# A change to a kernel

A Trainium2 kernel in raw Bass. Each change is traced through the code before it is run; then its result is given, and at the end why.

## The inputs

From the reference program:

~~~python
kernel_name = 'mk_seq_preln_d1_jaxref_r8_be3f04'
_drawn_inputs = setup_inputs
def setup_inputs(seed: int=0):
    np.random.seed(seed)
    _w = jnp.asarray
    def _L0_attn_setup():
        import jax, jax.numpy as jnp
        import numpy as np
        D_INNER, DT_RANK, D_STATE = (256, 64, 16)
        B_SZ, L = (2, 128)
        key = jax.random.key(seed)
        ks = jax.random.split(key, 4)
        x = jax.random.normal(ks[0], (B_SZ, L, D_INNER), dtype=jnp.float32)
        W_xproj = jax.random.normal(ks[1], (DT_RANK + 2 * D_STATE, D_INNER), dtype=jnp.float32) * (1.0 / np.sqrt(D_INNER))
        W_dt = jax.random.normal(ks[2], (D_INNER, DT_RANK), dtype=jnp.float32) * (1.0 / np.sqrt(DT_RANK))
        b_dt = jax.random.normal(ks[3], (D_INNER,), dtype=jnp.float32) * 0.01
        A_log = jnp.log(jnp.broadcast_to(jnp.arange(1, D_STATE + 1, dtype=jnp.float32), (D_INNER, D_STATE)))
        D = jnp.ones((D_INNER,), dtype=jnp.float32)
        return {'x': x, 'W_xproj': W_xproj, 'W_dt': W_dt, 'b_dt': b_dt, 'A_log': A_log, 'D': D}
    _L0_attn_in = _L0_attn_setup()
    def _L0_ffn_setup():
        import jax, jax.numpy as jnp
        import numpy as np
        B, S, D_IN, D_OUT, E = (4, 128, 256, 256, 32)
        MASK_DENSITY = 0.3
        THRESH = 0.5
        key = jax.random.key(seed)
        k_x, k_w, k_m, k_r = jax.random.split(key, 4)
        x = jax.random.normal(k_x, (B, S, D_IN), dtype=jnp.float32)
        bound = np.sqrt(1.0 / D_IN) * np.sqrt(3.0)
        weight = jax.random.uniform(k_w, (D_OUT, D_IN), minval=-bound, maxval=bound, dtype=jnp.float32)
        scale = jnp.ones((D_OUT,), dtype=jnp.float32)
        expert_masks = (jax.random.uniform(k_m, (E, D_OUT, D_IN)) < MASK_DENSITY).astype(jnp.float32)
        router_w = 0.01 * jax.random.normal(k_r, (E, D_IN), dtype=jnp.float32)
        return {'x': x, 'weight': weight, 'scale': scale, 'expert_masks': expert_masks, 'router_w': router_w}
    _L0_ffn_in = _L0_ffn_setup()
    _d = {'L0_attn_x': _L0_attn_in['x'], 'L0_attn_W_xproj': _L0_attn_in['W_xproj'], 'L0_attn_W_dt': _L0_attn_in['W_dt'], 'L0_attn_b_dt': _L0_attn_in['b_dt'], 'L0_attn_A_log': _L0_attn_in['A_log'], 'L0_attn_D': _L0_attn_in['D'], 'L0_ffn_weight': _L0_ffn_in['weight'], 'L0_ffn_scale': _L0_ffn_in['scale'], 'L0_ffn_expert_masks': _L0_ffn_in['expert_masks'], 'L0_ffn_router_w': _L0_ffn_in['router_w']}
    _x0 = _d['L0_attn_x']
    _d['L0_attn_x'] = jax.random.normal(jax.random.fold_in(jax.random.key(seed), 1), (2, 1024, 256), dtype=_x0.dtype)
    del _x0
    return _d
def setup_inputs(seed=0):
    import zlib
    import numpy as np
    out = dict(_drawn_inputs(seed))
    spreads = {'L0_attn_D': (1.0, 0.2), 'L0_ffn_scale': (1.0, 0.2)}
    factors = {'L0_attn_b_dt': 8.0}
    for name, (base, spread) in spreads.items():
        noise = np.random.default_rng([zlib.crc32(name.encode()), seed]).standard_normal(out[name].shape)
        drawn = base * np.exp(spread * noise) if base else spread * noise
        out[name] = jnp.asarray(drawn.astype(out[name].dtype))
    for name, factor in factors.items():
        out[name] = (out[name] * factor).astype(out[name].dtype)
    return out
~~~

## The kernel

This version passes the check below. Parts that the changes do not touch are left out, as marked.

~~~python
import concourse.bass as bass
from concourse import mybir
from contextlib import ExitStack
P = 128
B, L, D = 2, 1024, 256
R, N = 64, 16
E = 32
T = B * L
TB = T // P
LB = L // P
DH = D // P
HC = 512
LH = L // HC
M = 64
TILES = 64
SLOTS = TILES * M
BLOCKS = SLOTS // P
QUADS = TILES // 4
LOADS = QUADS // 2
ROW = 2 * D + 2
RING = 4
POOL_STATES = (2, 5, 8, 11, 14)
GROUPS = B * DH
TURNS = GROUPS * N
MASK_FROM = N + 4
SPAN = 2 * D + 2 - D
SKIP = 2 * T
EPS = 1e-5
C_ID, C_TRI, C_ONE, C_RE, C_TILE, C_GO, C_TOK, C_END = 0, 128, 256, 384, 416, 480, 992, 1008
def selective_scan_then_routed_ternary_ffn(nc, x, w_xproj, w_dt, b_dt, a_log, d_skip,
                                           weight, scale, masks, router_w, consts, out):
    fp32, fp16, bf16 = mybir.dt.float32, mybir.dt.float16, mybir.dt.bfloat16
    i32 = mybir.dt.int32
    ALU, ACT, AX = mybir.AluOpType, mybir.ActivationFunctionType, mybir.AxisListType
    xs = nc.dram_tensor("sorted_tokens", (SLOTS, ROW), fp32, kind="Internal").ap()
    bc_rows = nc.dram_tensor("bc_rows", (B, 2 * N, L), fp32, kind="Internal").ap()
    ctx = ExitStack()
    with ctx:
        def sb(name, shape, dt=fp32):
            return ctx.enter_context(nc.sbuf_tensor(name, shape, dt))
        def sem(name):
            return ctx.enter_context(nc.semaphore(name))
        cst = sb("cst", [P, C_END])
        ident = cst[:, C_ID:C_ID + P]
        ident16 = sb("ident16", [P, P], fp16)
# ... lines 46 to 52 left out
        rows = sb("rows", [P, TB, ROW])
# ... lines 54 to 63 left out
        scale_bc = sb("scale_bc", [P, D])
# ... lines 65 to 84 left out
        xs_sb = sb("xs_sb", [P, 4, 4, ROW])
# ... lines 86 to 92 left out
        wT = sb("wT", [P, E, DH, D], fp16)
        flat = "p a l -> p (a l)"
        before = prod[:, :, :].rearrange(flat)
# ... lines 96 to 104 left out
        after = dA[:, :, :].rearrange(flat)
# ... lines 106 to 108 left out
        xsT = xn[:, :, :].rearrange("p t d -> p (t d)")[:, 0:2 * 2 * 4 * 3 * M // 2].bitcast(fp16).rearrange(
            "p (j b q t) -> p j b q t", j=2, b=2, q=4)
        xsT_tiles = xsT.rearrange("p j b q (s t) -> p j (b q) s t", t=M)
        y_sb = cb[:, 0:2, :].rearrange("p j (q t d) -> p (j q) t d", t=2, d=D)
# ... lines 113 to 124 left out
        no_token = sb("no_token", [P, 8])
        to_token = sb("to_token", [P, 8], i32)
        zero = wT[:, E - 4:E, :, :].rearrange("p e h o -> p (e h o)").bitcast(fp32)[:, 0:ROW]
        bank = ctx.enter_context(nc.psum_tensor("bank", [P, 8, HC], fp32))
# ... lines 129 to 191 left out
        s_wm = sem("expert_weights_ready")
        s_wmp = sem("expert_weights_ready_from_gpsimd")
# ... lines 194 to 204 left out
        s_diffs = sem("scaled_diff_ready")
        s_tcol = sem("tile_experts_in_a_column")
        s_trow = sem("tile_experts_in_a_row")
        s_ex = sem("exp_ready")
        s_oh = sem("onehot_ready")
        s_inblk = sem("ranks_in_expert_ready")
        s_rank = sem("ranks_ready")
        s_pos = sem("positions_ready")
        s_te = sem("tile_experts_ready")
        s_scat = sem("scattered")
        s_xs = [sem(f"sorted_loaded{j}") for j in range(4)]
        s_xs0 = sem("first_quad_loaded")
        s_tps = sem("quad_transposed")
        s_tsb = sem("quad_evacuated")
        s_mm = sem("quad_multiplied")
        s_none = sem("no_token_found")
        s_to = sem("to_token_ready")
        s_ysb = sem("tiles_scaled")
        s_fin = sem("block_finished")
        s_out = [sem(f"quad_sent{f}") for f in range(4)]
        s_pad = sem("padding_zeroed")
        s_topw = sem("softmax_weights_ready")
        x_v = x.rearrange("b (t p) d -> p b t d", p=P)
        out_v = out.rearrange("b l d -> (b l) d")
        EARLY, LATE = 3, 4
        lanes = slice(R, 96)
        PROMPT = 2
        LAG = 3
        POOLED = TB - 4
        Q4 = TB // 4
        x1_bank = (2, 3, 4, 5, 5, 2, 3, 0)
        logit_bank = (6, 7)
        upto_bank, rank_bank, te_bank = 6, 4, 5
        sign_ps = bank[:, 1, :]
        diff, cand = ([bank[:, logit_bank[half], n * LB * E:(n + 1) * LB * E].rearrange("p (t e) -> p t e", e=E)
                       for half in range(B)] for n in range(2))
        where = bank[:, rank_bank, :].rearrange("p (t e) -> p t e", e=E)
        cnt, ntile = (bank[:, logit_bank[1], LB * E + n * E:LB * E + (n + 1) * E].bitcast(i32) for n in range(2))
        pos_f = bank[:, logit_bank[1], LB * E + 2 * E:LB * E + 2 * E + TB]
        pool_turns = [k for k in range(TURNS) if k % N in POOL_STATES]
        of_pool = [sum(1 for p in pool_turns if p < k) for k in range(TURNS + 1)]
        of_dve = [k - of_pool[k] for k in range(TURNS + 1)]
        masks_done = MASK_FROM + E
        def b_buffer(k):
            half = of_pool[k] % 2
            if k < masks_done:
                return yT[:, 1, half, :]
            return mask_sb[:, 2 * half:2 * half + 2, :, :].rearrange("p j h i -> p (j h i)")
        ROUTER_AT, CENTRE_AT, SIGNS_AT = MASK_FROM, MASK_FROM + 2, MASK_FROM + 4
        LOGITS_AT = {2 * N + 8 + t: t for t in range(LB)}
        HALF_LOGITS_AT = {3 * N + 8 + t: t for t in range(LB)}
        SOFT_AT = {1: 2, 4: 3, 11: 4, 13: 5, 15: 6, 17: 7}
        DELTA_AT = {2: 2, 5: 3, 12: 4, 14: 5, 16: 6, 18: 7}
        COPY_AT = {k + 1: m for k, m in DELTA_AT.items()}
        PROJECT_AT = {7: 0, 9: 1}
        HIGH_AT = {8: 0, 10: 1}
        MIDDLE_AT = {11: 0, 13: 1}
# ... lines 262 to 264 left out
        def _(sp):
            for q in range(4):
                sp.dma_start(x_sb[:, 4 * q:4 * q + 4, :], x_v[:, q // 2, 4 * (q % 2):4 * (q % 2) + 4, :]).then_inc(s_x[q], 16)
            sp.dma_start(w_nat[:, :, :], weight.rearrange("(h p) i -> p h i", p=P)).then_inc(s_late, 16)
            sp.dma_start(rw_nat[:, :], router_w).then_inc(s_late, 16)
            sp.dma_start(dsk[:, :], d_skip.rearrange("(h p) -> p h", p=P),
                         allow_slow_non_contiguous=True).then_inc(s_late, 16)
            sp.dma_start(scale_bc[:, :], scale.partition_broadcast(P)).then_inc(s_late, 16)
            def write_bc(b):
                sp.wait_ge(s_low, LH * (b + 1))
                sp.dma_start(bc_rows[b, :, :], xd[lanes, :]).then_inc(s_dump, 16)
            def load_c(k):
                b, n = k // (DH * N), k % N
                if k >= RING:
                    sp.wait_ge(s_prod, k - RING + 1)
                if k % (DH * N) == 0:
                    sp.wait_ge(s_dump, 16 * (b + 1))
                sp.dma_start(cb[:, k % RING, :], bc_rows[b, N + n, :].partition_broadcast(P)).then_inc(s_c[k % RING], 16)
            def load_b(i):
                k = pool_turns[i]
                b, n = k // (DH * N), k % N
                if i >= 2:
                    sp.wait_ge(s_scan, pool_turns[i - 2] + 1)
                if k >= masks_done:
                    sp.wait_ge(s_mps, E - 2 + 2 * (i % 2))
                sp.dma_start(b_buffer(k), bc_rows[b, n, :].partition_broadcast(P)).then_inc(s_bload[i % 2], 16)
            def write_zeros(blk):
                sp.dma_start(xs[blk * P:(blk + 1) * P, :], zero).then_inc(s_zeroed, 16)
            write_bc(0)
            load_c(0)
            load_c(1)
            if pool_turns:
                sp.wait_ge(s_xnps, 2 * DH * LH)
                load_b(0)
            load_c(2)
            load_c(3)
            if pool_turns:
                load_b(1)
            sp.wait_ge(s_zero, 1)
            for k in range(TURNS):
                for i in range(2, len(pool_turns)):
                    if k == max(pool_turns[i - 2], masks_done - 2 + 2 * (i % 2) if pool_turns[i] >= masks_done else 0):
                        load_b(i)
                if k + RING < TURNS - 1:
                    load_c(k + RING)
                if k < N:
                    write_zeros(2 * k)
                    write_zeros(2 * k + 1)
                if k == N - 4:
                    write_bc(1)
            xs_v = xs.rearrange("(g t p) c -> g p t c", t=4, p=P)
            sp.wait_ge(s_scat, 16 * TB)
            for g in range(LOADS):
                if g >= 4:
                    sp.wait_ge(s_tps, 2 * g - 6)
                    sp.wait_ge(s_fin, 4 * g - 12)
                if g == 0:
                    sp.dma_start(xs_sb[:, 0, 0:2, :], xs_v[0, :, 0:2, :]).then_inc(s_xs0, 16)
                    sp.dma_start(xs_sb[:, 0, 2:4, :], xs_v[0, :, 2:4, :]).then_inc(s_xs[0], 16)
                else:
                    sp.dma_start(xs_sb[:, g % 4, :, :], xs_v[g]).then_inc(s_xs[g % 4], 16)
        @block.gpsimd
        def _(pool):
            pool.memset(zero, 0.0).then_inc(s_zero, 1)
            pool.wait_ge(s_late, 16 * LATE)
            pool.wait_ge(s_cst, 16)
            pool.tensor_scalar(w_neg[:, :, :], w_nat[:, :, :], -0.25, None, ALU.is_lt).then_inc(s_sign, 1)
            pool.tensor_scalar(w_pos[:, :, :], w_nat[:, :, :], 0.25, None, ALU.is_gt).then_inc(s_sign, 1)
            pool.wait_ge(s_sign, 2)
            pool.tensor_tensor(w_nat[:, :, :], w_pos[:, :, :], w_neg[:, :, :], ALU.subtract).then_inc(s_wq, 1)
            for dh in range(DH):
                pool.tensor_scalar(diag_d[:, dh, :], ident, dsk[:, dh:dh + 1], None, ALU.mult).then_inc(s_diag, 1)
            pool.wait_ge(s_rstd, 2)
            for t in range(POOLED, TB):
                pool.tensor_scalar(xn[:, t, :], x_sb[:, t, :], mv[:, t, 0:1], rstd[:, t:t + 1],
                                   ALU.subtract, ALU.mult).then_inc(s_xnpool, 1)
            def bx(k):
                i, b, dh = of_pool[k], k // (DH * N), k // N % DH
                pool.wait_ge(s_bload[i % 2], 16 * (i // 2 + 1))
                pool.wait_ge(s_u, 2 if k < N else 4 if k < 2 * N else 8)
                pool.tensor_tensor(b_buffer(k), b_buffer(k), u[:, dh, b * L:(b + 1) * L], ALU.mult).then_inc(s_gbx, 1)
            def product(k):
                j = k % RING
                pool.wait_ge(s_c[j], 16 * (k // RING + 1))
                pool.wait_ge(s_scan, k + 1)
                if k >= RING:
                    pool.wait_ge(s_sum, k - 3)
                pool.tensor_tensor(prod[:, j, :], h[:, j, :], cb[:, j, :], ALU.mult).then_inc(s_prod, 1)
            def bc_subtract_high(c):
                pool.wait_ge(s_bchi, c + 1)
                pool.tensor_tensor(bc_rest[lanes, c, :], xd[lanes, c * HC:(c + 1) * HC], bc3[lanes, L + c * HC:L + (c + 1) * HC],
                                   ALU.subtract).then_inc(s_rest, 1)
                pool.wait_ge(s_rest, c + 1)
            def bc_subtract_middle(c):
                pool.wait_ge(s_bcmid, c + 1)
                pool.tensor_tensor(bc_low[lanes, c, :], bc_rest[lanes, c, :], bc_mid[lanes, c, :], ALU.subtract).then_inc(s_bclow, 1)
                pool.wait_ge(s_bclow, c + 1)
# ... lines 362 to 375 left out
            pool.tensor_tensor(mine, mine, wqT[:, :, :].rearrange("p h o -> p (h o)").unsqueeze(1).to_broadcast([P, 8, DH * D]),
                               ALU.mult).then_inc(s_wmp, 1)
            for q in range(Q4 // 2):
                pool.wait_ge(s_hi, q + 1)
# ... lines 380 to 382 left out
            pool.wait_ge(s_zeroed, 16 * BLOCKS)
            for t in range(TB):
                if t == 0 or t == PROMPT:
                    pool.wait_ge(s_pos, 1 if t == 0 else 2)
                if t % LB == 0:
                    pool.wait_ge(s_topw, t // LB + 1)
                if t >= LB and t % 4 == 0:
                    pool.wait_ge(s_lov, t // 4 - Q4 // 2 + 1)
                pool.indirect_dma_start(xs, bass.IndirectOffsetOnAxis(ap=pos[:, t:t + 1], axis=0),
                                        rows[:, t, :], None).then_inc(s_scat, 16)
            pool.memset(xsT_tiles[:, :, :, 1, :].rearrange("p j a t -> p (j a) t"), 0.0).then_inc(s_pad, 1)
            for q in range(QUADS):
                f = q % 4
                for blk in range(2):
                    pool.wait_ge(s_fin, q * 2 + (blk + 1))
                    pool.indirect_dma_start(out_v, bass.IndirectOffsetOnAxis(ap=to_token[:, 2 * f + blk:2 * f + blk + 1], axis=0),
                                            y_sb[:, f, blk, :], None, bounds_check=T - 1, oob_is_err=False).then_inc(s_out[f], 16)
            for f in range(4):
                pool.wait_ge(s_out[f], 32 * (QUADS // 4))
        @block.scalar
        def _(act):
# ... lines 404 to 406 left out
            act.dma_start(bdt[:, :], b_dt.rearrange("(h p) -> p h", p=P),
                          allow_slow_non_contiguous=True).then_inc(s_early, 16)
            act.dma_start(alog[:, :, :], a_log.rearrange("(h p) n -> p h n", p=P)).then_inc(s_alog, 16)
            act.preload_act_table_set("natural_log_exp_and_others")
            def rstd_guess(n, blocks):
                act.wait_ge(s_ve, n)
                act.activation(lnv[:, blocks], ve[:, blocks], ACT.Ln).then_inc(s_lnv, 1)
                act.wait_ge(s_lnv, n)
                act.activation(r0[:, blocks], lnv[:, blocks], ACT.Exp, scale=-0.5).then_inc(s_r0, 1)
            def xnT_out(b, q, src):
                act.wait_ge(s_xnps, DH * LH * b + q + 1)
                dh, c = q % DH, q // DH
                act.activation(xnT[:, dh, b * L + c * HC:b * L + (c + 1) * HC], src, ACT.Copy).then_inc(s_xnsb, 1)
            def low_out(b, c, src):
                act.wait_ge(s_xd, LH * b + c + 1)
                if b:
                    act.wait_ge(s_z, DH * LH)
                    act.wait_ge(s_bc3, LH)
                    act.wait_ge(s_dump, 16)
                act.activation(xd[:, c * HC:(c + 1) * HC], src[0:96, :], ACT.Copy).then_inc(s_low, 1)
            def soft_part(m, src):
                dh = m // 2 % DH
                bias = bdt[:, dh:dh + 1]
# ... lines 430 to 434 left out
                act.activation(zb[:, m % 4, :], src, ACT.Identity, bias=bias)
                act.activation(soft[:, m % 4, :], src, ACT.Abs, bias=bias).then_inc(s_abs, 1)
                act.wait_ge(s_abs, m + 1)
                act.activation(soft[:, m % 4, :], soft[:, m % 4, :], ACT.Exp, scale=-1.0).then_inc(s_exp, 1)
                act.wait_ge(s_exp, m + 1)
                act.activation(soft[:, m % 4, :] if m < 2 else delta_ps, soft[:, m % 4, :], ACT.Ln, bias=1.0).then_inc(s_soft, 1)
            def delta_out(m):
                dh, c = m // 2 % DH, m % 2
                cols = slice(m // 4 * L + c * HC, m // 4 * L + (c + 1) * HC)
                act.wait_ge(s_u, m + 1)
                act.activation(delta[:, dh, cols], delta_ps, ACT.Copy).then_inc(s_dsb, 1)
            def bc_move(c, part):
                src = (bc_mid, bc_low)[part]
                act.activation(bc3[32 * part:32 * part + 32, L + c * HC:L + (c + 1) * HC], src[lanes, c, :],
                               ACT.Copy).then_inc(s_bc3, 1)
            rstd_guess(1, slice(0, LB))
            wd_ps, wx_ps = bank[0:R, 6, 0:D], bank[:, 6, D:D + DH * 96]
# ... lines 452 to 465 left out
            def load_mask(e):
                act.dma_start(mask_sb[:, e % 4, :, :], masks[e:e + 1, :, :].rearrange("e (h p) i -> p (e h) i", p=P)
                              ).then_inc(s_mask[e % 4], 16)
            def mask_out(e):
                act.wait_ge(s_mps, e + 1)
                if e + 4 < E:
                    load_mask(e + 4)
                if e == E - 4:
                    act.wait_ge(s_zeroed, 16 * BLOCKS)
                act.activation(wT[:, e, :, :].rearrange("p h o -> p (h o)"), mask_ps, ACT.Copy).then_inc(s_wt, 1)
            def decay(k):
                b, dh, n = k // (DH * N), k // N % DH, k % N
                if k in pool_turns:
                    to = b_ps[k % 2]
                    if k >= 2:
                        act.wait_ge(s_scan, k - 1)
                else:
                    to = dA[:, k % RING, :]
                    if k >= RING:
                        act.wait_ge(s_scan, k - 3)
                act.activation(to, delta[:, dh, b * L:(b + 1) * L], ACT.Exp, scale=a_neg[:, dh, n:n + 1]).then_inc(s_da, 1)
            def y_out(g, c=None):
                act.wait_ge(s_sum, N * (g + 1) if c is None else TURNS + c)
                cols = slice(0, L) if c is None else slice(c * HC, (c + 1) * HC)
                act.activation(yT[:, g // DH, g % DH, cols], yacc[:, cols], ACT.Copy).then_inc(s_yT, 1)
# ... lines 491 to 531 left out
            act.activation(tri_bf[:, :], cst[:, C_TRI:C_TRI + P], ACT.Copy).then_inc(s_cast, 1)
            act.activation(ones_bf[:, :], cst[:, C_ONE:C_ONE + P], ACT.Copy).then_inc(s_cast, 1)
            def x1_out(r):
                act.wait_ge(s_yps, r + 1)
                act.activation(x1[:, 2 * r:2 * r + 2, :], bank[:, x1_bank[r], :].rearrange("p (t d) -> p t d", d=D),
                               ACT.Copy).then_inc(s_x1, 1)
            def apply(t):
                act.activation(xn[:, t, :], x1[:, t, :], ACT.Identity, scale=rstd[:, t:t + 1],
                               bias=shift[:, t:t + 1]).then_inc(s_xn2, 1)
            def high_part(q):
                act.activation(high_low[:, 4 * q:4 * q + 4, 0:D], xn[:, 4 * q:4 * q + 4, :], ACT.Copy).then_inc(s_hi, 1)
            def exp_of(half):
                t = slice(half * LB, (half + 1) * LB)
                act.wait_ge(s_diffs, half + 1)
                act.activation(ex[:, t, :], ex[:, t, :], ACT.Exp).then_inc(s_ex, 1)
# ... lines 547 to 579 left out
            act.wait_ge(s_xn2v, 4)
            high_part(3)
            def quad_out(q, j, head=False):
                act.wait_ge(s_tps, q + 1)
                if not head:
                    act.wait_ge(s_mm, q - 1)
                act.activation(xsT_tiles[:, j, :, 0::2, :], bank[:, j, :].bitcast(fp16).rearrange("p (a s t) -> p a s t", s=2, t=M),
                               ACT.Copy).then_inc(s_tsb, 1)
            act.wait_ge(s_pad, 1)
            quad_out(0, 0, head=True)
            quad_out(1, 1, head=True)
            with act.Fori(1, QUADS // 2) as i:
                for j in range(2):
                    quad_out(i * 2 + j, j)
        @block.vector
        def _(dve):
            step = [0]
            def then_next(ins):
                step[0] += 1
                ins.then_inc(s_dve, 1)
                dve.wait_ge(s_dve, step[0])
            def norm_stats(blocks, src=x_sb, between=None):
                for t in range(blocks.start, blocks.stop):
                    if x_wait and t % 4 == 0:
                        dve.wait_ge(s_x[t // 4], 16)
                    last = dve.bn_stats(st[:, t, :], src[:, t, :])
# ... lines 606 to 610 left out
                then_next(last)
                dve.tensor_scalar(ve[:, blocks], mv[:, blocks, 1], EPS, None, ALU.add).then_inc(s_ve, 1)
                if between is not None:
                    between(1)
            def norm_apply(n, blocks, done, src=x_sb, apply=None):
                dve.wait_ge(s_r0, n)
                then_next(dve.tensor_tensor(rr[:, blocks], r0[:, blocks], r0[:, blocks], ALU.mult))
                then_next(dve.tensor_tensor(rt[:, blocks], rr[:, blocks], ve[:, blocks], ALU.mult))
                then_next(dve.tensor_scalar(rr[:, blocks], rt[:, blocks], -0.5, 1.5, ALU.mult, ALU.add))
                dve.tensor_tensor(rstd[:, blocks], rr[:, blocks], r0[:, blocks], ALU.mult).then_inc(s_rstd, 1)
                dve.wait_ge(s_rstd, n)
                for t in range(blocks.start, blocks.stop if apply is None else apply):
                    dve.tensor_scalar(xn[:, t, :], src[:, t, :], mv[:, t, 0:1], rstd[:, t:t + 1],
                                      ALU.subtract, ALU.mult).then_inc(done, 1)
            def bc_parts():
                half = [slice(c * HC, (c + 1) * HC) for c in range(LH)]
# ... lines 627 to 631 left out
                for n, one in enumerate(steps):
                    for c in range(LH):
                        if n:
                            dve.wait_ge(s_dve, step[0] - 1)
                        else:
                            dve.wait_ge(s_low, c + 1)
                        one(c).then_inc(s_dve, 1)
                        step[0] += 1
                for c in range(LH):
                    dve.wait_ge(s_dve, step[0] - 1 + c)
                    dve.tensor_copy(bc3[32:64, half[c]], bc_low[lanes, c, :]).then_inc(s_bc3, 1)
            def bc_high(c):
                dve.wait_ge(s_low, LH + c + 1)
                dve.tensor_copy(bc3[lanes, L + c * HC:L + (c + 1) * HC], xd[lanes, c * HC:(c + 1) * HC]).then_inc(s_bchi, 1)
            def bc_middle(c):
                dve.wait_ge(s_rest, c + 1)
                dve.tensor_copy(bc_mid[lanes, c, :], bc_rest[lanes, c, :]).then_inc(s_bcmid, 1)
            def delta_u(m):
                b, dh, c = m // 4, m // 2 % DH, m % 2
                cols = slice(b * L + c * HC, b * L + (c + 1) * HC)
                dve.wait_ge(s_soft, m + 1)
                to = delta[:, dh, cols] if m < 2 else delta_ps
                dve.scalar_tensor_tensor(to, zb[:, m % 4, :], 0.0, soft[:, m % 4, :] if m < 2 else to, ALU.max, ALU.add).then_inc(s_delta, 1)
                dve.wait_ge(s_delta, m + 1)
                dve.tensor_tensor(u[:, dh, cols], to, xnT[:, dh, cols], ALU.mult).then_inc(s_u, 1)
# ... lines 657 to 717 left out
            def rstd_and_shift(half):
                blocks = slice(half * LB, half * LB + LB)
                dve.wait_ge(s_r0, half + 3)
                then_next(dve.tensor_tensor(rr[:, blocks], r0[:, blocks], r0[:, blocks], ALU.mult))
                then_next(dve.tensor_tensor(rt[:, blocks], rr[:, blocks], ve[:, blocks], ALU.mult))
                then_next(dve.tensor_scalar(rr[:, blocks], rt[:, blocks], -0.5, 1.5, ALU.mult, ALU.add))
                dve.tensor_tensor(rstd[:, blocks], rr[:, blocks], r0[:, blocks], ALU.mult).then_inc(s_rstd, 1)
                dve.wait_ge(s_rstd, half + 3)
                dve.scalar_tensor_tensor(shift[:, blocks], mv[:, blocks, 0], -1.0, rstd[:, blocks],
                                         ALU.mult, ALU.mult).then_inc(s_shift, 1)
            from_end = cst[:, C_RE:C_RE + E].unsqueeze(1).to_broadcast([P, LB, E])
            def largest(half):
                t = slice(half * LB, (half + 1) * LB)
                dve.wait_ge(s_logit, half + 1)
                then_next(dve.tensor_reduce(mx[:, t], diff[half], AX.X, ALU.max))
                dve.tensor_tensor(diff[half], diff[half], mx[:, t].unsqueeze(2).to_broadcast([P, LB, E]), ALU.subtract).then_inc(s_diff, 1)
            def one_hot(half):
                t = slice(half * LB, (half + 1) * LB)
                dve.wait_ge(s_diff, half + 1)
                then_next(dve.scalar_tensor_tensor(cand[half], diff[half], 0.0, from_end, ALU.is_equal, ALU.mult))
                then_next(dve.tensor_reduce(first[:, t], cand[half], AX.X, ALU.max))
                dve.tensor_tensor(oh[:, t, :], cand[half], first[:, t].unsqueeze(2).to_broadcast([P, LB, E]), ALU.is_equal).then_inc(s_oh, 1)
            def scaled(half):
                t = slice(half * LB, (half + 1) * LB)
                dve.tensor_tensor(ex[:, t, :], diff[half], rstd[:, t].unsqueeze(2).to_broadcast([P, LB, E]),
                                  ALU.mult).then_inc(s_diffs, 1)
            def weights(half):
                t = slice(half * LB, (half + 1) * LB)
                dve.wait_ge(s_ex, half + 1)
                then_next(dve.tensor_reduce(se[:, t], ex[:, t, :], AX.X, ALU.add))
                dve.reciprocal(top_w[:, t], se[:, t])
                dve.tensor_copy(token[:, t], cst[:, C_TOK + half * LB:C_TOK + (half + 1) * LB]).then_inc(s_topw, 1)
# ... lines 750 to 784 left out
            then_next(dve.tensor_scalar(past, incl[0:TILES, :], cst[0:TILES, C_TOK:C_TOK + 1], None, ALU.is_lt))
            dve.tensor_reduce(te_f, past, AX.X, ALU.add).then_inc(s_tcol, 1)
            dve.wait_ge(s_trow, 1)
            dve.tensor_scalar(te[:, :], bank[0:1, te_bank, 0:TILES], float(E - 1), None, ALU.min).then_inc(s_te, 1)
            dve.wait_ge(s_wt, E)
            dve.wait_ge(s_w2, 4)
            dve.wait_ge(s_wps, 5)
            for e in range(0, E - 8, 8):
                eight = wT[:, e:e + 8, :, :].rearrange("p e h o -> p e (h o)")
                dve.tensor_tensor(eight, eight, sign_ps.unsqueeze(1).to_broadcast([P, 8, DH * D]), ALU.mult).then_inc(s_wm, 1)
            def finish(q, s, times, sent=None):
                f, rows_of = s % 4, xs_sb[:, s // 2, 2 * (s % 2):2 * (s % 2) + 2, :]
                here = slice(2 * f, 2 * f + 2)
                dve.wait_ge(s_xs0 if s == 0 and sent is None else s_xs[s // 2], times)
                if sent is not None:
                    dve.wait_ge(s_out[f], sent)
                dve.tensor_scalar(no_token[:, here], rows_of[:, :, SPAN - 1], 0.0, float(SKIP), ALU.is_equal, ALU.mult).then_inc(s_none, 1)
                dve.wait_ge(s_mm, q + 1)
                dve.tensor_tensor(y_sb[:, f, :, :], bank[:, 2 + f, :].rearrange("p (t d) -> p t d", t=2),
                                  scale_bc[:, :].unsqueeze(1).to_broadcast([P, 2, D]), ALU.mult).then_inc(s_ysb, 1)
                dve.wait_ge(s_none, q + 1)
                dve.scalar_tensor_tensor(to_token[:, here], no_token[:, here], -1.0, rows_of[:, :, SPAN - 1],
                                         ALU.add, ALU.add).then_inc(s_to, 1)
                dve.wait_ge(s_ysb, q + 1)
                dve.wait_ge(s_to, q + 1)
                for blk in range(2):
                    dve.scalar_tensor_tensor(y_sb[:, f, blk, :], y_sb[:, f, blk, :], rows_of[:, blk, SPAN - 2:SPAN - 1],
                                             rows_of[:, blk, SPAN:SPAN + D], ALU.mult, ALU.add).then_inc(s_fin, 1)
            for s in range(8):
                finish(s, s, 16, sent=32 if s >= 4 else None)
            with dve.Fori(1, QUADS // 8) as i:
                for s in range(8):
                    finish(i * 8 + s, s, i * 16 + 16, sent=i * 64 + 32 * (s // 4))
        @block.tensor
        def _(pe):
            wd_ps, wx_ps = bank[0:R, 6, 0:D], bank[:, 6, D:D + DH * 96]
            pe.wait_ge(s_cst, 16)
            pe.wait_ge(s_early, 16 * EARLY)
# ... lines 823 to 826 left out
            mm.then_inc(s_wps, 1)
            def turn_xn(b, q, dst):
                dh, c = q % DH, q // DH
                for t in range(4):
                    blk = b * LB + 4 * c + t
                    if blk < POOLED:
                        pe.wait_ge(s_xn, blk + 1)
                    else:
                        pe.wait_ge(s_xnpool, blk - POOLED + 1)
                    mm = pe.transpose(dst[:, t * P:(t + 1) * P], xn[:, blk, dh * P:(dh + 1) * P], ident)
                mm.then_inc(s_xnps, 1)
            def project(b, c, dst):
                cols = slice(b * L + c * HC, b * L + (c + 1) * HC)
                pe.wait_ge(s_xnsb, DH * LH * b + DH * (c + 1))
                for dh in range(DH):
                    mm = pe.matmul(dst[0:96, :], wxT[:, dh, :], xnT[:, dh, cols], start=(dh == 0), stop=(dh == DH - 1))
                mm.then_inc(s_xd, 1)
            def delta_in(m, dst):
                b, dh, c = m // 4, m // 2 % DH, m % 2
                pe.wait_ge(s_low, LH * b + c + 1)
                pe.matmul(dst, wdT[:, dh * P:(dh + 1) * P], xd[0:R, c * HC:(c + 1) * HC], start=True, stop=True).then_inc(s_z, 1)
            for q in range(DH * LH):
                turn_xn(0, q, bank[:, q, :])
# ... lines 850 to 855 left out
            def prepare(k):
                if k in SOFT_AT:
                    m = SOFT_AT[k]
                    pe.wait_ge(s_abs, m)
                    pe.wait_ge(s_low, LH if m < 4 else B * LH)
                    delta_in(m, w_ps)
                if k in PROJECT_AT:
                    c = PROJECT_AT[k]
                    pe.wait_ge(s_abs, 4)
                    pe.wait_ge(s_low, LH + c)
                    project(1, c, w_ps)
# ... lines 867 to 869 left out
            def b_rows(k):
                b, n = k // (DH * N), k % N
                if k >= 2:
                    pe.wait_ge(s_scan, k - 1)
                for c in range(LH):
                    cols = slice(b * L + c * HC, b * L + (c + 1) * HC)
                    mm = pe.matmul(b_ps[k % 2][:, c * HC:(c + 1) * HC], pick[:, n:n + 1].to_broadcast([96, P]),
                                   bc3[:, cols], start=True, stop=True)
                mm.then_inc(s_bready, 1)
            def turn_signs(dst):
                for ic in range(DH):
                    for oc in range(DH):
                        mm = pe.transpose(dst[:, ic * D + oc * P:ic * D + (oc + 1) * P],
                                          w_nat[:, oc, ic * P:(ic + 1) * P], ident)
                mm.then_inc(s_wps, 1)
            def turn_mask(e, j, times):
                pe.wait_ge(s_mask[j], times)
                pe.wait_ge(s_wt, e)
                for ic in range(DH):
                    for oc in range(DH):
                        mm = pe.transpose(mask_ps[:, ic * D + oc * P:ic * D + (oc + 1) * P],
                                          mask_upper[:, j, oc, ic * P:(ic + 1) * P], ident_bf[:, :])
                mm.then_inc(s_mps, 1)
            def skip_and_residual(g, t):
                b, dh = g // DH, g % DH
                cols = yacc[:, t * P:(t + 1) * P]
                pe.matmul(cols, diag_d[:, dh, :], xnT[:, dh, b * L + t * P:b * L + (t + 1) * P],
                          start=False, stop=False, skip_group_check=True)
                pe.matmul(cols, x_sb[:, b * LB + t, dh * P:(dh + 1) * P], ident,
                          start=False, stop=False, skip_group_check=True)
            def sums(k, j, first=False, last=False, apart=False):
                if k < TURNS - 1:
                    pe.wait_ge(s_prod, k + 1)
                for c in range(LH):
                    if k == TURNS - 1:
                        pe.wait_ge(s_last, c + 1)
                    mm = pe.matmul(yacc[:, c * HC:(c + 1) * HC], ident, prod[:, j, c * HC:(c + 1) * HC],
                                   start=first, stop=last, skip_group_check=True)
                    if apart and c == 0:
                        mm.then_inc(s_sum, 1)
                mm.then_inc(s_sum, 1)
# ... lines 911 to 919 left out
            def logits(half, t, dh, first):
                return pe.matmul(bank[:, logit_bank[half], t * E:(t + 1) * E], yT[:, half, dh, t * P:(t + 1) * P],
                                 rw_mid[:, dh, :], start=first, stop=(dh == DH - 1), skip_group_check=True)
            def last_c_row():
                k = TURNS - 1
                pe.wait_ge(s_scan, k)
                for c in range(LH):
                    cols = slice(L + c * HC, L + (c + 1) * HC)
                    mm = pe.matmul(b_ps[(k + 1) % 2][:, c * HC:(c + 1) * HC], pick[:, N + k % N:N + k % N + 1].to_broadcast([96, P]),
                                   bc3[:, cols], start=True, stop=True)
                mm.then_inc(s_crow, 1)
# ... lines 931 to 977 left out
            def turn_x1(r):
                for t in range(2):
                    for dh in range(DH):
                        blk = 2 * r + t
                        mm = pe.transpose(bank[:, x1_bank[r], t * D + dh * P:t * D + (dh + 1) * P],
                                          yT[:, blk // LB, dh, (blk % LB) * P:(blk % LB + 1) * P], ident)
                mm.then_inc(s_yps, 1)
# ... lines 985 to 999 left out
            for r in range(4, 8):
                turn_x1(r)
            def keep_clock(n, dst):
                for _ in range(n):
                    pe.matmul(dst, ident16[:, :], wqT[:, :, :].rearrange("p h o -> p (h o)"), start=True, stop=True)
            pe.wait_ge(s_oh, 2)
            pe.wait_ge(s_cast, 3)
            oh_f = oh[:, :, :].rearrange("p t e -> p (t e)")
            pe.matmul(bank[:, upto_bank, :].rearrange("p (e t) -> p e t", e=E), ones_bf[:, :], oh[:, :, :].rearrange("p t e -> p e t"),
                      start=True, stop=True)
            pe.matmul(bank[:, rank_bank, :], tri_bf[:, :], oh_f, start=True, stop=True).then_inc(s_rank, 1)
            turn_signs(sign_ps)
            pe.wait_ge(s_x1, 8)
            pe.wait_ge(s_tcol, 1)
            pe.matmul(bank[0:1, te_bank, 0:TILES], te_f, ident[0:TILES, 0:TILES], start=True, stop=True).then_inc(s_trow, 1)
            pe.wait_ge(s_te, 1)
            pe.wait_ge(s_scat, 16 * TB)
            keep_clock(8, bank[:, 5, :])
            pe.wait_ge(s_wm, E // 8 - 1)
            pe.wait_ge(s_wmp, 1)
            def turn(q, s, times, head=False):
                j = s % 2
                pe.wait_ge(s_xs0 if s == 0 and head else s_xs[s // 2], times)
                if not head:
                    pe.wait_ge(s_tsb, q - 1)
                tps = bank[:, j, :].bitcast(fp16)
                parts = xs_sb[:, s // 2, 2 * (s % 2):2 * (s % 2) + 2, 0:D].bitcast(fp16)
                for blk in range(2):
                    for part in range(4):
                        at = (4 * blk + part) * P
                        mm = pe.transpose(tps[:, at:at + P], parts[:, blk, part * P:(part + 1) * P], ident16[:, :])
                mm.then_inc(s_tps, 1)
            def experts_of(q):
                _, experts = nc.values_load_multi_w_load_instructions(
                    te[0:1, bass.ds(q * 4, 4)], engines=[mybir.EngineType.PE], min_val=0, max_val=E - 1,
                    skip_runtime_bounds_check_because="VectorE takes the minimum with E - 1, and a count is not negative")
                return experts
            def multiply(q, f, experts, head=False):
                pe.wait_ge(s_tsb, q + 1)
                if not head:
                    pe.wait_ge(s_ysb, q - 3)
                for tile in range(4):
                    blk, odd = tile // 2, tile % 2
                    for part in range(4):
                        mm = pe.matmul(bank[:, 2 + f, blk * D:(blk + 1) * D],
                                       xsT[:, f % 2, blk, part, odd * M:odd * M + P],
                                       wT[:, bass.ds(experts[tile], 1), part % 2, :].rearrange("p e o -> p (e o)"),
                                       start=(odd == 0 and part == 0), stop=(odd == 1 and part == 3))
                mm.then_inc(s_mm, 1)
            experts = [experts_of(q) for q in range(2)]
            for s in range(8):
                turn(s, s, 16, head=(s < 2))
                if s:
                    multiply(s - 1, (s - 1) % 4, experts[(s - 1) % 2], head=(s < 5))
                    experts[(s - 1) % 2] = experts_of(s + 1)
            with pe.Fori(1, QUADS // 8) as i:
                for s in range(8):
                    turn(i * 8 + s, s, i * 16 + 16)
                    multiply(i * 8 + (s - 1), (s - 1) % 4, experts_of(i * 8 + (s - 1)))
            multiply(QUADS - 1, 3, experts_of(QUADS - 1))
_INS = ['L0_attn_x', 'L0_attn_W_xproj', 'L0_attn_W_dt', 'L0_attn_b_dt', 'L0_attn_A_log', 'L0_attn_D',
        'L0_ffn_weight', 'L0_ffn_scale', 'L0_ffn_expert_masks', 'L0_ffn_router_w']
def _constants():
    import numpy as np
    c = np.zeros((P, C_END), np.float32)
    c[:, C_ID:C_ID + P] = np.eye(P)
    c[:, C_TRI:C_TRI + P] = np.triu(np.ones((P, P)), 1) - 1
    c[:, C_ONE:C_ONE + P] = 1.0
    c[:, C_RE:C_RE + E] = E - np.arange(E)
    c[:, C_TILE:C_TILE + TILES] = np.arange(TILES)
    c[:, C_GO:C_GO + E * TB] = np.arange(E * TB) % TB > 0
    c[:, C_TOK:C_TOK + TB] = 1 + np.arange(P)[:, None] + P * np.arange(TB)
    return c
def kernel(**inputs):
# ... lines 1074 to 1079 left out
    for name in _INS + ["constants"]:
        a = _constants() if name == "constants" else _np.ascontiguousarray(inputs[name])
        arrays[f"in_{name}_dram"] = a
        args.append(nc.dram_tensor(f"in_{name}_dram", a.shape, _mybir.dt.from_np(a.dtype), kind="ExternalInput").ap())
    args.append(nc.dram_tensor("out_0_dram", (B, L, D), _mybir.dt.float32, kind="ExternalOutput").ap())
# ... lines 1085 to 1088 left out
~~~

## The check

Each version is built for the chip and then run in the instruction-level simulator with its race detector on. The run must end, and the outputs must be finite and agree with the reference within bounds. A version can fail by a data race, a semaphore race, a deadlock, NaN or inf, wrong values, a read of memory that it has not written, or a refusal by the build. The simulator fills memory that was never written with NaN and refuses most reads of bytes that still belong to an earlier tile. The race detector takes semaphore waits and drains, with what follows from them, as order. Queue order serves between TensorE's matmuls and transposes, except in the row-tile case below; on another engine it does not order a compute instruction's write after an earlier compute instruction's read, whatever the distance. It also counts as data races, when nothing orders them, two engines on one PSUM bank and 32-partition quadrant, reads included; two matmuls from different row tiles of one tiling mode into one bank and quadrant; and two Pool instructions in which different Q7 cores both read or both write the same 16 partitions, the cores being counted from each operand's start partition. A wait on an engine's compute instruction covers its earlier compute instructions. Most reads of SBUF or PSUM bytes last written under another tensor's name are refused, padding included.

## Change 1, to the kernel above

~~~diff
--- before.py
+++ after.py
@@ -211,9 +211,13 @@
         s_rank = sem("ranks_ready")
         s_pos = sem("positions_ready")
         s_te = sem("tile_experts_ready")
-        s_scat = sem("scattered")
+        s_scat0 = sem("early_blocks_scattered")
+        s_scat = sem("late_blocks_scattered")
         s_xs = [sem(f"sorted_loaded{j}") for j in range(4)]
-        s_xs0 = sem("first_quad_loaded")
+        s_xs0 = [sem(f"first_quad_block_loaded{n}") for n in range(2)]
+        s_tps0 = sem("first_block_transposed")
+        s_tsb0 = sem("first_block_evacuated")
+        s_mm0 = sem("first_block_multiplied")
         s_tps = sem("quad_transposed")
         s_tsb = sem("quad_evacuated")
         s_mm = sem("quad_multiplied")
@@ -231,11 +235,13 @@
         PROMPT = 2
         LAG = 3
         POOLED = TB - 4
+        NEARLY = TB - 2
         Q4 = TB // 4
         x1_bank = (2, 3, 4, 5, 5, 2, 3, 0)
         logit_bank = (6, 7)
         upto_bank, rank_bank, te_bank = 6, 4, 5
         sign_ps = bank[:, 1, :]
+        first_tps, first_y = bank[:, 6, 0:D].bitcast(fp16), bank[:, 7, 0:D]
         diff, cand = ([bank[:, logit_bank[half], n * LB * E:(n + 1) * LB * E].rearrange("p (t e) -> p t e", e=E)
                        for half in range(B)] for n in range(2))
         where = bank[:, rank_bank, :].rearrange("p (t e) -> p t e", e=E)
@@ -313,13 +319,15 @@
                 if k == N - 4:
                     write_bc(1)
             xs_v = xs.rearrange("(g t p) c -> g p t c", t=4, p=P)
-            sp.wait_ge(s_scat, 16 * TB)
+            sp.wait_ge(s_scat0, 16 * NEARLY)
+            sp.wait_ge(s_scat, 16 * (TB - NEARLY))
             for g in range(LOADS):
                 if g >= 4:
                     sp.wait_ge(s_tps, 2 * g - 6)
                     sp.wait_ge(s_fin, 4 * g - 12)
                 if g == 0:
-                    sp.dma_start(xs_sb[:, 0, 0:2, :], xs_v[0, :, 0:2, :]).then_inc(s_xs0, 16)
+                    for n in range(2):
+                        sp.dma_start(xs_sb[:, 0, n:n + 1, :], xs_v[0, :, n:n + 1, :]).then_inc(s_xs0[n], 16)
                     sp.dma_start(xs_sb[:, 0, 2:4, :], xs_v[0, :, 2:4, :]).then_inc(s_xs[0], 16)
                 else:
                     sp.dma_start(xs_sb[:, g % 4, :, :], xs_v[g]).then_inc(s_xs[g % 4], 16)
@@ -389,7 +397,7 @@
                 if t >= LB and t % 4 == 0:
                     pool.wait_ge(s_lov, t // 4 - Q4 // 2 + 1)
                 pool.indirect_dma_start(xs, bass.IndirectOffsetOnAxis(ap=pos[:, t:t + 1], axis=0),
-                                        rows[:, t, :], None).then_inc(s_scat, 16)
+                                        rows[:, t, :], None).then_inc(s_scat0 if t < NEARLY else s_scat, 16)
             pool.memset(xsT_tiles[:, :, :, 1, :].rearrange("p j a t -> p (j a) t"), 0.0).then_inc(s_pad, 1)
             for q in range(QUADS):
                 f = q % 4
@@ -586,7 +594,15 @@
                 act.activation(xsT_tiles[:, j, :, 0::2, :], bank[:, j, :].bitcast(fp16).rearrange("p (a s t) -> p a s t", s=2, t=M),
                                ACT.Copy).then_inc(s_tsb, 1)
             act.wait_ge(s_pad, 1)
-            quad_out(0, 0, head=True)
+            for blk in range(2):
+                if blk == 0:
+                    act.wait_ge(s_tps0, 1)
+                    src, done = first_tps, s_tsb0
+                else:
+                    act.wait_ge(s_tps, 1)
+                    src, done = bank[:, 0, :].bitcast(fp16)[:, 4 * P:8 * P], s_tsb
+                act.activation(xsT_tiles[:, 0, 4 * blk:4 * blk + 4, 0::2, :], src.rearrange("p (a s t) -> p a s t", s=2, t=M),
+                               ACT.Copy).then_inc(done, 1)
             quad_out(1, 1, head=True)
             with act.Fori(1, QUADS // 2) as i:
                 for j in range(2):
@@ -795,7 +811,7 @@
             def finish(q, s, times, sent=None):
                 f, rows_of = s % 4, xs_sb[:, s // 2, 2 * (s % 2):2 * (s % 2) + 2, :]
                 here = slice(2 * f, 2 * f + 2)
-                dve.wait_ge(s_xs0 if s == 0 and sent is None else s_xs[s // 2], times)
+                dve.wait_ge(s_xs[s // 2], times)
                 if sent is not None:
                     dve.wait_ge(s_out[f], sent)
                 dve.tensor_scalar(no_token[:, here], rows_of[:, :, SPAN - 1], 0.0, float(SKIP), ALU.is_equal, ALU.mult).then_inc(s_none, 1)
@@ -810,7 +826,31 @@
                 for blk in range(2):
                     dve.scalar_tensor_tensor(y_sb[:, f, blk, :], y_sb[:, f, blk, :], rows_of[:, blk, SPAN - 2:SPAN - 1],
                                              rows_of[:, blk, SPAN:SPAN + D], ALU.mult, ALU.add).then_inc(s_fin, 1)
-            for s in range(8):
+            def finish_first():
+                for blk in range(2):
+                    one, here = xs_sb[:, 0, blk, :], slice(blk, blk + 1)
+                    dve.wait_ge(s_xs0[blk], 16)
+                    no = dve.tensor_scalar(no_token[:, here], one[:, SPAN - 1:SPAN], 0.0, float(SKIP), ALU.is_equal, ALU.mult)
+                    if blk == 0:
+                        then_next(no)
+                        dve.wait_ge(s_mm0, 1)
+                    else:
+                        no.then_inc(s_none, 1)
+                        dve.wait_ge(s_mm, 1)
+                        dve.wait_ge(s_none, 1)
+                    y = dve.tensor_tensor(y_sb[:, 0, blk, :], first_y if blk == 0 else bank[:, 2, D:2 * D], scale_bc[:, :], ALU.mult)
+                    to = dve.scalar_tensor_tensor(to_token[:, here], no_token[:, here], -1.0, one[:, SPAN - 1:SPAN], ALU.add, ALU.add)
+                    if blk == 0:
+                        then_next(to)
+                    else:
+                        y.then_inc(s_ysb, 1)
+                        to.then_inc(s_to, 1)
+                        dve.wait_ge(s_ysb, 1)
+                        dve.wait_ge(s_to, 1)
+                    dve.scalar_tensor_tensor(y_sb[:, 0, blk, :], y_sb[:, 0, blk, :], one[:, SPAN - 2:SPAN - 1],
+                                             one[:, SPAN:SPAN + D], ALU.mult, ALU.add).then_inc(s_fin, 1)
+            finish_first()
+            for s in range(1, 8):
                 finish(s, s, 16, sent=32 if s >= 4 else None)
             with dve.Fori(1, QUADS // 8) as i:
                 for s in range(8):
@@ -1013,13 +1053,11 @@
             pe.wait_ge(s_tcol, 1)
             pe.matmul(bank[0:1, te_bank, 0:TILES], te_f, ident[0:TILES, 0:TILES], start=True, stop=True).then_inc(s_trow, 1)
             pe.wait_ge(s_te, 1)
-            pe.wait_ge(s_scat, 16 * TB)
-            keep_clock(8, bank[:, 5, :])
-            pe.wait_ge(s_wm, E // 8 - 1)
-            pe.wait_ge(s_wmp, 1)
+            pe.wait_ge(s_scat0, 16 * NEARLY)
+            keep_clock(16, bank[:, 5, :])
             def turn(q, s, times, head=False):
                 j = s % 2
-                pe.wait_ge(s_xs0 if s == 0 and head else s_xs[s // 2], times)
+                pe.wait_ge(s_xs[s // 2], times)
                 if not head:
                     pe.wait_ge(s_tsb, q - 1)
                 tps = bank[:, j, :].bitcast(fp16)
@@ -1047,11 +1085,34 @@
                                        start=(odd == 0 and part == 0), stop=(odd == 1 and part == 3))
                 mm.then_inc(s_mm, 1)
             experts = [experts_of(q) for q in range(2)]
-            for s in range(8):
-                turn(s, s, 16, head=(s < 2))
-                if s:
-                    multiply(s - 1, (s - 1) % 4, experts[(s - 1) % 2], head=(s < 5))
-                    experts[(s - 1) % 2] = experts_of(s + 1)
+            def turn_first(blk):
+                pe.wait_ge(s_xs0[blk], 16)
+                parts = xs_sb[:, 0, blk, 0:D].bitcast(fp16)
+                dst = first_tps if blk == 0 else bank[:, 0, :].bitcast(fp16)[:, 4 * P:8 * P]
+                for part in range(4):
+                    mm = pe.transpose(dst[:, part * P:(part + 1) * P], parts[:, part * P:(part + 1) * P], ident16[:, :])
+                mm.then_inc(s_tps0 if blk == 0 else s_tps, 1)
+            def multiply_first(blk):
+                pe.wait_ge(s_tsb0 if blk == 0 else s_tsb, 1)
+                dst = first_y if blk == 0 else bank[:, 2, D:2 * D]
+                for odd in range(2):
+                    for part in range(4):
+                        mm = pe.matmul(dst, xsT[:, 0, blk, part, odd * M:odd * M + P],
+                                       wT[:, bass.ds(experts[0][2 * blk + odd], 1), part % 2, :].rearrange("p e o -> p (e o)"),
+                                       start=(odd == 0 and part == 0), stop=(odd == 1 and part == 3))
+                mm.then_inc(s_mm0 if blk == 0 else s_mm, 1)
+            for blk in range(2):
+                turn_first(blk)
+            pe.wait_ge(s_wm, E // 8 - 1)
+            pe.wait_ge(s_wmp, 1)
+            turn(1, 1, 16, head=True)
+            for blk in range(2):
+                multiply_first(blk)
+            experts[0] = experts_of(2)
+            for s in range(2, 8):
+                turn(s, s, 16)
+                multiply(s - 1, (s - 1) % 4, experts[(s - 1) % 2], head=(s < 5))
+                experts[(s - 1) % 2] = experts_of(s + 1)
             with pe.Fori(1, QUADS // 8) as i:
                 for s in range(8):
                     turn(i * 8 + s, s, i * 16 + 16)
~~~

### Trace

1. Hunks in order.
 - Semaphores: `s_scat` splits into `s_scat0` and `s_scat`; `s_xs0` becomes a pair; `s_tps0`, `s_tsb0`, `s_mm0` are new.
 - Names: `NEARLY` = 14; `first_tps` = bank 6, fp32 columns 0:256 as fp16; `first_y` = bank 7, columns 0:256.
 - SP: waits on both scatter semaphores; load 0 becomes three DMAs.
 - Pool: scatters 0..13 increment `s_scat0`, 14 and 15 increment `s_scat`.
 - ScalarE: quad 0 is evacuated in two halves, from bank 6 and from bank 0's upper half.
 - VectorE: `finish` loses its `s_xs0` case; `finish_first` handles quad 0 per block; `finish` starts at s = 1.
 - TensorE: shorter scatter wait, 16 clock matmuls, `turn_first`, the `s_wm`/`s_wmp` waits moved down, `multiply_first`, loop from 2.

2. Scatter counts. Pool issues 14 DMAs of 16 on `s_scat0` (224) and 2 on `s_scat` (32). SP waits for 224 and 32, TensorE for 224. Each wait is the full total of its semaphore, so no partial completions of several DMAs can meet it. Could TensorE overwrite something that scatters 14 and 15 still read? They read `rows` and `pos` in SBUF, and TensorE writes only PSUM. The loads of `xs` still follow both waits.

3. Load 0. `xs_sb[:, 0, n:n + 1, :]` receives `xs_v[0, :, n:n + 1, :]`, both [128, 1, 514], each DMA on its own semaphore. `s_xs[0]` still gets 16 from blocks 2:4, then 32 after load 4. `turn(8, 0, 32)` and `finish(8, 0, 32)` agree. Load 4 needs `s_tps` at 2 and `s_fin` at 4, so block reads by quads 0 and 1 come first.

4. Bank 6 is now written before the `s_wm` wait. Does anyone still read it? Logits and `upto_bank` live there. VectorE's known uses come before `te`, whose `s_te` TensorE has waited for, and that covers earlier VectorE instructions. The printed VectorE work between `te` and `finish_first` is the `wT` multiply, which reads bank 1 alone. For ScalarE, the printed reader of nearby banks is `x1_out`, covered by `pe.wait_ge(s_x1, 8)`. Lines 547 to 579 are left out, but the printed lines around them, `exp_of` and `high_part`, work on SBUF names. No conflict can be shown.

5. Bank 0's upper half is also written early. Its previous user is `x1_bank[7]` = 0, read by `x1_out(7)`, again closed by `s_x1` at 8. The mask evacuations are earlier on ScalarE's queue, and that wait covers them also. Bank 1, in contrast, holds `sign_ps`, which VectorE reads up to `s_wm` = 3. `turn(1, 1, 16, head=True)` writes bank 1, and it stands after `pe.wait_ge(s_wm, E // 8 - 1)`. `turn_first` never touches bank 1.

6. `keep_clock(16, bank[:, 5, :])`: bank 5 was read for `te` by VectorE, and `s_te` precedes. The count changes only how often the bank is overwritten. Its next use is `multiply(3, 3)`, with a start flag.

7. Shapes. `first_tps` is [128, 512] fp16. `turn_first` fills it with four 128-column transposes from `xs_sb[:, 0, blk, 0:D]`, also 512 fp16 wide. For block 1 the target is fp16 512:1024 of bank 0. ScalarE views 512 as a=4, s=2, t=64; the target `xsT_tiles[:, 0, 4*blk:4*blk+4, 0::2, :]` is [128, 4, 2, 64], since 3M columns give slots 0, 1, 2 and the step keeps 0 and 2. The (b q) index 4*blk+part matches `xsT[:, 0, blk, part, ...]`. The fp16 transposes are contiguous with even runs, which the Trainium skill's PSUM page says land at their own addresses.

8. Does ScalarE write `xsT` (bytes of `xn`) before old `xn` readers end, now that it is not held by `s_wm`? `act.wait_ge(s_pad, 1)` remains in front. Pool's memset follows its own low-part work and waits for `s_lov` 1 (t=8) and 2 (t=12). A wait on Pool's memset inherits those. The reads are ordered, and the zero slot is written before TensorE reads it through `s_tsb0`.

9. Evacuation counts. Block 0: `s_tps0` 1, `s_tsb0` 1. Block 1: `s_tps` 1, `s_tsb` 1. Quad 1: `s_tps` 2, then `s_tsb` 2. `turn(2)` waits for `s_tsb` ≥ 1, so bank 0 is evacuated before reuse; bank 6 is not reused. `quad_out(2, 0)` waits for `s_tps` 3 and `s_mm` 1; `s_mm` 1 comes from the last matmul of `multiply_first(1)`, and matmuls finish in order, so both halves of `xsT[:, 0]` have been read. A middle turn, q=8, needs `s_tsb` 7: quads 0..6, as intended.

10. `multiply_first`. For odd=0 the stationary columns are 0:128 (tile, zeros), for odd=1 64:192 (zeros, tile). Experts are indices 0,1 for block 0 and 2,3 for block 1, as in `experts[tile]`. Output block 0 is in bank 7, block 1 in bank 2 columns 256:512, each a single closed group of eight. Weights: both `s_wm` and `s_wmp` precede. Bank 7's earlier VectorE users (`pos_f` and `cnt` among them) are before `te`; bank 2's x1 reader is before `s_x1` 8.

11. Register handles. `experts[0]` serves quad 0, then quad 2; at s=2 `experts[1]` serves quad 1 and becomes quad 3; at s=7 `experts[0]` serves quad 6. The loop's first trip does quad 7 with a fresh load, f = 3. No quad is skipped or repeated.

12. `finish_first`, block 0: `no_token[:, 0:1]` is written, `then_next` waits. `s_mm0` guards `first_y`. The product carries no increment; is it ordered before the in-place final instruction? `then_next(to)` waits on the following VectorE instruction, and such a wait covers earlier ones. Block 1: `s_none` 1 guards `to`; `s_mm` 1 guards bank 2; `s_ysb` and `s_to` are both waited. After it, `s_none`, `s_ysb`, `s_to` are 1 and `s_fin` is 2, exactly the old values, so `finish(1)` waiting for 2 is consistent. Operands are [128, 1] and [128, 256], with one PSUM input at most.

13. Pool's output DMA for quad 0 block 0 waits for `s_fin` 1. It reads `to_token[:, 0:1]` and `y_sb[:, 0, 0]`, while VectorE goes on to columns 1:2 and block 1: disjoint bytes. `finish(4)` waits for `s_out[0]` 32 before rewriting either. `multiply(4, 0)` waits for `s_ysb` 1, which comes after both PSUM reads of quad 0.

14. Bank overlap in the head, some of the pairs: ScalarE on 6 while TensorE writes 0; ScalarE on 0 while TensorE writes 1 or 7; VectorE on 7 while TensorE writes 2, 0 or 3. All of these pairs differ.

15. Cycle check: TensorE's turns need loads; ScalarE needs `s_pad`, after scatter issue; `s_wm` needs `s_wt` and `s_w2` from earlier work; VectorE reaches `finish_first` after the `wT` products. Pool's output waits need `s_fin` only. No backward edge is added.

16. Weighed together: every count, bank and shape agrees. The riskiest new access is the early transposes into bank 6, closed by `pe.wait_ge(s_te, 1)` for VectorE and `pe.wait_ge(s_x1, 8)` for the printed ScalarE reads. A remaining risk is an unprinted reader of banks 6 or 7. The forecast is a pass.

Verdict before the run: it passes the check (chance of passing: 89 in 100).

### Result

The version passed the check. It also gave the right result on a Trainium2 chip.

## Why change 1 passed

A near version failed with a semaphore race:

~~~text
SemaphoreRace: PE (I-2944) waits for semaphore $188 scattered >= 224, which can be met by Pool (I-636) (incremented it to 16), Pool (I-639) (incremented it to 32), Pool (I-643) (incremented it to 48), Pool (I-646) (incremented it to 64), Pool (I-649) (incremented it to 80), Pool (I-652) (incremented it to 96), Pool (I-655) (incremented it to 112), Pool (I-658) (incremented it to 128), Pool (I-663) (incremented it to 144), Pool (I-666) (incremented it to 160), Pool (I-669) (incremented it to 176), Pool (I-672) (incremented it to 192), Pool (I-676) (incremented it to 208), Pool (I-679) (incremented it to 224) and also by Pool (I-643) (incremented it to 48), Pool (I-646) (incremented it to 64), [cut]
~~~

From that version to this one:

~~~diff
--- before.py
+++ after.py
@@ -212,5 +212,6 @@
         s_pos = sem("positions_ready")
         s_te = sem("tile_experts_ready")
-        s_scat = sem("scattered")
+        s_scat0 = sem("early_blocks_scattered")
+        s_scat = sem("late_blocks_scattered")
         s_xs = [sem(f"sorted_loaded{j}") for j in range(4)]
         s_xs0 = [sem(f"first_quad_block_loaded{n}") for n in range(2)]
@@ -235,4 +236,5 @@
         LAG = 3
         POOLED = TB - 4
+        NEARLY = TB - 2
         Q4 = TB // 4
         x1_bank = (2, 3, 4, 5, 5, 2, 3, 0)
@@ -318,5 +320,6 @@
                     write_bc(1)
             xs_v = xs.rearrange("(g t p) c -> g p t c", t=4, p=P)
-            sp.wait_ge(s_scat, 16 * TB)
+            sp.wait_ge(s_scat0, 16 * NEARLY)
+            sp.wait_ge(s_scat, 16 * (TB - NEARLY))
             for g in range(LOADS):
                 if g >= 4:
@@ -395,5 +398,5 @@
                     pool.wait_ge(s_lov, t // 4 - Q4 // 2 + 1)
                 pool.indirect_dma_start(xs, bass.IndirectOffsetOnAxis(ap=pos[:, t:t + 1], axis=0),
-                                        rows[:, t, :], None).then_inc(s_scat, 16)
+                                        rows[:, t, :], None).then_inc(s_scat0 if t < NEARLY else s_scat, 16)
             pool.memset(xsT_tiles[:, :, :, 1, :].rearrange("p j a t -> p (j a) t"), 0.0).then_inc(s_pad, 1)
             for q in range(QUADS):
@@ -1051,5 +1054,5 @@
             pe.matmul(bank[0:1, te_bank, 0:TILES], te_f, ident[0:TILES, 0:TILES], start=True, stop=True).then_inc(s_trow, 1)
             pe.wait_ge(s_te, 1)
-            pe.wait_ge(s_scat, 16 * (TB - 2))
+            pe.wait_ge(s_scat0, 16 * NEARLY)
             keep_clock(16, bank[:, 5, :])
             def turn(q, s, times, head=False):
~~~

The easiest place to break was the shortened scatter wait on TensorE. Pool issues 16 scatters of 16 each, 256 in all, and TensorE now wants to go on after 14.

In the near version all sixteen incremented `s_scat`, and TensorE waited for `16 * (TB - 2)` = 224. The message says that wait can be met by the first fourteen increments "and also by" another set, whose list is cut. That set likely includes the last two scatters in place of earlier ones. The skill's DMA page gives the reason: a DMA's engines finish independently, so a count below the total of DMAs in flight does not show which have landed.

Here `.then_inc(s_scat0 if t < NEARLY else s_scat, 16)` puts 14 × 16 = 224 on one semaphore and 2 × 16 = 32 on the other. Both 224 waits, on TensorE and SP, and SP's 32 wait are then full totals, which only one set can meet. The first load of `xs` still follows both.

The printed TensorE work between that wait and `turn_first` is `keep_clock`, which writes bank 5, and two `experts_of` calls, which load from `te`; neither reads the scattered rows; `turn_first` waits on `s_xs0[blk]`, which follows SP's waits. So the near version's fault is an ambiguous wait by the checker's rule, and no chip run of that version is shown.

The early transposes use bank 6 and bank 0. `sign_ps` in bank 1 stays untouched until `s_wm` reaches 3.

The trace in hindsight. The forecast was right. Step 2 decided it: it recounted 224 and 32 and saw that "Each wait is the full total of its semaphore", the very property the near version lacked. Steps 5 and 9 to 13 close the other real risks, namely bank 1, the evacuation counts, the expert handles and the unchanged final values of `s_none`, `s_ysb`, `s_to` and `s_fin`. Step 4 rested on left-out lines for unprinted readers of bank 6, and step 8 on them for other readers of `xn`. The pass settles both doubts for the checker, and the correct result on the chip is consistent with that.

To carry over. When a wait is lowered to let an engine go on after some of a series of DMAs, check that each increment of the semaphore that the wait does not count is ordered after the wait or after the increments that it counts; a semaphore of their own for those DMAs, waited for at its full total, leaves no such increment.
